# A change to a kernel

A Trainium2 kernel in raw Bass. Each change is traced through the code before it is run; then its result is given, and at the end why.

## The inputs

The reference program's inputs, by name, type and shape:

~~~text
x: float32 [8, 128, 512]
ctx_4096: float32 [8, 128, 512]
mask_BxSxS2_bk0: bool [8, 128, 128]
g_xattn: float32 [1]
g_ffn: float32 [1]
L0_xattn_position_bias: float32 [32, 128, 128]
L0_xattn_ln_weight: float32 [512]
L0_xattn_w_q: float32 [4096, 512]
L0_xattn_w_k: float32 [4096, 512]
L0_xattn_w_v: float32 [4096, 512]
L0_xattn_w_out: float32 [512, 4096]
L0_ffn_base_W: float32 [512, 512]
L0_ffn_base_b: float32 [512]
L0_ffn_router_W: float32 [15, 512]
L0_ffn_router_b: float32 [15]
L0_ffn_A: float32 [8, 16, 512]
L0_ffn_B: float32 [8, 512, 16]
L0_ffn_expert_map: int32 [15]
~~~

## The kernel

This version passes the check below. Parts that the changes do not touch are left out, as marked.

~~~python
from contextlib import ExitStack
import concourse.bass as bass
from concourse import mybir
F32 = mybir.dt.float32
F32R = mybir.dt.float32r
U8 = mybir.dt.uint8
I32 = mybir.dt.int32
ALU = mybir.AluOpType
ACT = mybir.ActivationFunctionType
AX = mybir.AxisListType
P = 128
B, S, D = 8, 128, 512
H, DH = 32, 128
DC = D // P
HALVES = 2
BH = B // HALVES
TH = BH * S
# ... lines 18 to 25 left out
Q32 = S // 32
NR, E, R = 15, 8, 16
ER = E * R
RW = ER + 16
# ... lines 30 to 37 left out
def build(nc, x, ctxT, mask, g_xattn, g_ffn, bias, lnw, wqk, wv, wo, baseT, base_b, loraR, router_b,
          lora_B, expert_map, qk_units, p_rows, out):
    with ExitStack() as ctx:
        def psum(name, shape):
            return ctx.enter_context(nc.psum_tensor(name, shape, F32))
        def sem(name):
            return ctx.enter_context(nc.semaphore(name))
        def sb(name, shape, dt=F32):
            return ctx.enter_context(nc.sbuf_tensor(name, shape, dt))
        def loaded_and_low(name, shape):
            with ExitStack() as until_split:
                raw = until_split.enter_context(nc.sbuf_tensor(f"{name}_raw", shape, F32))
            return raw, sb(f"{name}_lo", shape, F32R)
        c_hi, c_lo = sb("c_hi", [P, 4, 2, TH], F32R), sb("c_lo", [P, 4, 2, TH], F32R)
        acc = sb("acc", [P, B, D])
        maskneg = sb("maskneg", [P, B, S])
        mask8 = sb("mask8", [P, B, S], U8)
        row_bc = sb("row_bc", [P, D])
# ... lines 56 to 66 left out
        rms_in, rms_r = sb("rms_in", [P, 2, BH]), sb("rms_r", [P, 2, BH])
        rb_bc = sb("rb_bc", [P, NR])
        emap = sb("emap", [P, NR], I32)
        emap_f = sb("emap_f", [P, NR])
        eidx = sb("eidx", [P, E], I32)
        eidx_f = sb("eidx_f", [P, E])
        onehot = sb("onehot", [P, E, NR])
        lg = sb("lg", [P, BH, NR])
        lmax, lsum, lrec = sb("lmax", [P, BH]), sb("lsum", [P, BH]), sb("lrec", [P, BH])
        le, probs = sb("le", [P, BH, NR]), sb("probs", [P, BH, NR])
        top8 = sb("top8", [P, BH, 8])
        rest = sb("rest", [P, BH, NR])
        chosen = sb("chosen", [P, BH, NR])
        we = sb("we", [P, BH, E])
        with ExitStack() as first_phase:
            def sb_a(name, shape, dt=F32):
                return first_phase.enter_context(nc.sbuf_tensor(name, shape, dt))
            t_hi, t_lo = sb_a("t_hi", [P, 4, 2, TH], F32R), sb_a("t_lo", [P, 4, 2, TH], F32R)
            x_hi, x_lo = sb_a("x_hi", [P, 3, 2, TH], F32R), sb_a("x_lo", [P, 3, 2, TH], F32R)
            stage = sb_a("stage", [P, 4, 2, TH])
            xn = sb_a("xn", [P, 4, D])
            ct_more = sb_a("ct_more", [P, 2, 2, TH])
            w_raw = sb_a("w_raw", [P, 2, 8, 2 * DH])
            spare_a = sb_a("spare_a", [P, 3, TH])
            w_hi, w_lo = sb_a("w_hi", [P, 2, 7, 2 * DH], F32R), sb_a("w_lo", [P, 2, 7, 2 * DH], F32R)
            U1 = sb_a("U1", [P, TH])
            U2 = sb_a("U2", [P, 2, TH])
            U3 = sb_a("U3", [P, TH])
            unit_out = sb_a("unit_out", [P, 4, TH])
        V = sb("V", [P, 8, HU, DH])
# ... lines 97 to 103 stand in the diff
        bias4 = sb("bias4", [P, 2, HU, S])
        bm = sb("bm", [P, HU, S])
        s_sb, p_exp, p_norm = sb("s_sb", [P, HU, S]), sb("p_exp", [P, HU, S]), sb("p_norm", [P, HU, S])
        out_more = sb("out_more", [P, D])
        y_ring = sb("y_ring", [P, 2, D])
        spare = sb("spare", [P, D])
# ... lines 110 to 121 stand in the diff
        Kb = psum("Kb", [P, D])
        Vb = psum("Vb", [P, D])
        QP = psum("QP", [P, TH])
        Ob = psum("Ob", [P, D])
        ld_w0 = [sem("ld_w0a"), sem("ld_w0b")]
        ld_w = [sem("ld_w0"), sem("ld_w1")]
        ld_c = [[sem(f"ld_c{k}_{c}") for c in range(2)] for k in range(4)]
        ld_x = [sem("ld_xA"), sem("ld_xB")]
        ld_lnw, ld_mask, ld_gate, ld_small = sem("ld_lnw"), sem("ld_mask"), sem("ld_gate"), sem("ld_small")
        ld_bias = sem("ld_bias")
        ld_bb = sem("ld_bb")
        ld_wv, ld_o = ([ld_c[k][c] for k in range(4)] for c in range(2))
        ld_qk = [sem(f"ld_qk{k}") for k in range(4)]
        ld_base, ld_lora, ld_loraB = sem("ld_base"), sem("ld_lora"), sem("ld_loraB")
        ld_x2 = [sem("ld_x2A"), sem("ld_x2B")]
        st = [sem(f"st{i}") for i in range(4)]
        stored = [sem("stored0"), sem("stored1")]
        ident_zero, ident_done, consts_done = sem("ident_zero"), sem("ident_done"), sem("consts_done")
        c_hi_done = [sem(f"c_hi_done{k}") for k in range(4)]
        c_lo_done = [sem(f"c_lo_done{k}") for k in range(4)]
        ct_done, xt_done = sem("ct_done"), sem("xt_done")
        t_hi_done = [sem(f"t_hi_done{k}") for k in range(4)]
        t_lo_done = [sem(f"t_lo_done{k}") for k in range(4)]
        w0_hi, w0_lo, plain_done = sem("w0_hi"), sem("w0_lo"), sem("plain_done")
        s_add, w1_hi, w1_lo, w2_hi, w2_lo = (sem(n) for n in ("s_add", "w1_hi", "w1_lo", "w2_hi", "w2_lo"))
        w1a_hi, w1a_lo = sem("w1a_hi"), sem("w1a_lo")
        m_done = {i: sem(f"m{i}_done") for i in range(1, 8)}
        u1_done, u2_done, u3_done = sem("u1_done"), sem("u2_done"), sem("u3_done")
        c11_done, c12_done, c22_done = sem("c11_done"), sem("c12_done"), sem("c22_done")
        unit_done = [sem(f"unit_done{i}") for i in range(4)]
        bn_done, stats_done, ms_done = sem("bn_done"), sem("stats_done"), sem("ms_done")
        rstd_done, rms_done = sem("rstd_done"), sem("rms_done")
        mean_done, scale_done, centred_done = sem("mean_done"), sem("scale_done"), sem("centred_done")
        hidden_done, xn_done, xt_psum, xev_done = (sem(n) for n in ("hidden_done", "xn_done", "xt_psum", "xev_done"))
        x_hi_done, x_lo_done = sem("x_hi_done"), sem("x_lo_done")
        tanh_done, mask_done, valid_done = sem("tanh_done"), sem("mask_done"), sem("valid_done")
        wv_hi_done, wv_lo_done = sem("wv_hi_done"), sem("wv_lo_done")
        wo_hi_done, wo_lo_done = sem("wo_hi_done"), sem("wo_lo_done")
        scores_done, pv_done = sem("scores_done"), sem("pv_done")
        blocks_done, rows_done = sem("blocks_done"), sem("rows_done")
        pt_done = [sem("pt_done0"), sem("pt_done1")]
        a_hi_done, a_lo_done = sem("a_hi_done"), sem("a_lo_done")
        s_done, exp_done, bm_done = sem("s_done"), sem("exp_done"), sem("bm_done")
        max_done, rinv_done, rscale_done, norm_done = (sem(n) for n in (
            "max_done", "rinv_done", "rscale_done", "norm_done"))
        v_done, v_out = sem("v_done"), sem("v_out")
        o_done, acc_done = sem("o_done"), sem("acc_done")
# ... lines 169 to 175 stand in the diff
        block = ctx.enter_context(nc.Block())
        def reached(eng, s, n):
            if not isinstance(n, int) or n > 0:
                eng.wait_ge(s, n)
        def f32(ap):
            return ap.bitcast(F32)
        def tok(j):
            return slice(j * S, (j + 1) * S)
        def flat(t):
            names = "abcd"[:len(t.shape) - 1]
            return t.ap().rearrange(f"p {' '.join(names)} -> p ({' '.join(names)})")
        X = [flat(Sb)[:, 0:D], flat(Sb)[:, D:2 * D]]
        Y = flat(Ab)[:, 0:D]
        Z = [flat(Ab)[:, D:2 * D], Kb[:, :]]
        C11, C12, C22 = Vb[:, :], Ob[:, :], Ob[:, :]
        xT_bank = QP[:, :]
        ct_raw = [xn[:, 0:2, :], xn[:, 2:4, :], ct_more[:, 0, :, :], ct_more[:, 1, :, :]]
        xt_at = {T1: B11, T3: B12, T2: B22, T4: B21}
        def w_loaded(n):
            return w_raw[:, n % 2, :, :].rearrange("p (a b) n -> p a (b n)", b=2)[:, 0::3, :]
        R11, R21, R12, R22 = range(4)
        plain_bank = [[X[0], Z[0], Ob[:, :], QP[:, :]], [X[1], Y, Z[1], Vb[:, :]]]
        def J(n):
            return n + 1 - PLAIN
        def x_columns(t, j):
            b = tok(j % BH)
            return t[:, 0:2, :, b].rearrange("p k c n -> p (k c) n") if j < BH else t[:, 2, :, b]
        def x_columns_psum(j):
            chunks = xT_bank.rearrange("p (c n) -> p c n", c=DC)
            return chunks if j < BH else chunks[:, 2:4, :]
        def c_tile(t, j, c):
            return t[:, 2 * (j // BH) + c // 2, c % 2, tok(j % BH)]
# ... lines 208 to 218 left out
        def s_bank(u, b):
            return heads(QP[:, :]) if isinstance(u, int) and u < EARLY else heads(flat(Sb)[:, b % 2 * D:b % 2 * D + D])
        def a_bank(b):
            return heads(flat(Ab)[:, b % 2 * D:b % 2 * D + D])
        out_bank = [Ob[:, :], QP[:, :], Ob[:, :], Vb[:, :], Ob[:, :], Vb[:, :], Ob[:, :], Vb[:, :]]
        yT_bank = [QP[:, :], Kb[:, :]] * 3 + [QP[:, :], QP[:, :]]
        RL = [flat(Sb)[:, k * D:k * D + 2 * RW].rearrange("p (i n) -> p i n", i=2) for k in range(2)]
        base_bank = [flat(Ab)[:, 0:D], flat(Ab)[:, D:2 * D], Ob[:, :], Vb[:, :]]
# ... lines 227 to 231 left out
        def _(sp):
            def load_w(n):
                if n - 2 < PLAIN:
                    reached(sp, w0_lo, 3 * (n - 1))
# ... lines 236 to 245 left out
            def load_wv(g, q, k):
                if k == 0:
                    reached(sp, v_done, B * (g - 1))
                sp.dma_start(v_raw[q][:, k, :], wv[g, :, k, :]).then_inc(ld_wv[k], 16)
            def load_wo(g, q, k):
                if k == 0:
                    reached(sp, o_done, B * (g - 1))
# ... lines 253 to 264 left out
            def load_bias(g, q):
                reached(sp, bm_done, B * (g - 1))
# ... lines 267 to 282 left out
            sp.dma_start(row_bc[:, :], lnw.broadcast_to([P, D])).then_inc(ld_lnw, 16)
# ... lines 284 to 288 left out
            for n in range(JOBS + 1):
                if 0 < n and n + 2 < JOBS:
                    load_w(n + 2)
                if n == 14:
                    sp.wait_ge(xn_done, B)
                    sp.dma_start(row_bc[:, :], base_b.broadcast_to([P, D])).then_inc(ld_bb, 16)
                if n == 19:
                    for k in range(4):
                        sp.wait_ge(t_lo_done[k], 2)
                    for k in range(DC):
# ... lines 299 to 332 left out
                load_unit(0, 6)
                load_blocks(0, 2)
                sp.wait_ge(scores_done, 4)
                load_unit(0, 7)
                sp.wait_ge(m_done[4], J(JOBS - 1))
                for k in range(3):
                    load_wv(1, 1, k)
            def group(g, q):
                first, last = (isinstance(g, int) and g == n for n in (0, GROUPS - 1))
                for b in range(4 if first else 0, B):
                    if first and b == 7:
                        for i in range(4):
                            sp.wait_ge(st[i], 16 * JOBS)
                    before = (g, b - 1) if b > 0 else (g - 1, B - 1)
                    store_blocks(*before)
                    if not (last and b >= B - 4):
                        sp.wait_ge(scores_done, B * g + b + 1)
                        load_unit(g + (b + 4) // B, (b + 4) % B)
                    load_blocks(*before)
                    if 1 <= b <= 4 and not last:
                        load_wv(g + 1, 1 - q, b - 1)
                    if b >= 5 and not last:
                        load_wo(g + 1, 1 - q, b - 5)
                    if b == 0:
                        load_wo(g, q, 3)
                    if b == (4 if first else 1) and not last:
                        load_bias(g + 1, 1 - q)
                    if first and b > 3 and b < 7:
                        store((R22, R21, R12)[b - 4], JOBS - 1)
                    if last and b == 0:
# ... lines 363 to 369 stand in the diff
                        sp.dma_start(x_again[:, b % 2, :], x[:, b, :]).then_inc(ld_x2[b % 2], 16)
                    if last and b == 5:
                        sp.wait_ge(o_done, LAST)
                        sp.dma_start(base_raw[:, :, :], baseT).then_inc(ld_base, 16)
            first_units()
            group(0, 0)
            with sp.Fori(0, GROUPS // 2 - 1) as pair:
                for k in range(2):
                    group(2 * pair + 1 + k, 1 - k)
            group(GROUPS - 1, 1)
            store_blocks(GROUPS - 1, B - 1)
            load_blocks(GROUPS - 1, B - 1)
            for j in range(B):
                sp.wait_ge(f_out, j + 1)
                sp.dma_start(out[:, j, :], out_ring[j % 2]).then_inc(stored[j % 2], 16)
            for done in stored:
                sp.wait_ge(done, 16 * (B // 2))
        @block.gpsimd
        def _(pool):
            pool.memset(ident[:, :], 0.0).then_inc(ident_zero, 1)
            pool.memset(half_neg[:, :], -0.5).then_inc(consts_done, 1)
            pool.iota(eidx[:, :], pattern=[[1, E]], base=0, channel_multiplier=0).then_inc(consts_done, 1)
            pool.wait_ge(ident_zero, 1)
            pool.affine_select(out=ident[:, :], in_=ident[:, :], compare_op=ALU.not_equal, fill=1.0,
                               base=0, pattern=[[-1, P]], channel_multiplier=1).then_inc(ident_done, 1)
            pool.wait_ge(consts_done, 2)
            def first_weights_lo(n):
                first = 0
                if n == G + 1:
                    pool.wait_ge(w1a_hi, 1)
# ... lines 400 to 419 left out
            def split_wv_lo(g, q, k):
                pool.wait_ge(wv_hi_done, DC * g + k + 1)
# ... lines 422 to 427 left out
            def bias_and_mask(g, b, q):
                reached(pool, s_done, B * g + b)
                if b == 0:
                    pool.wait_ge(ld_bias, 16 * (g + 1))
                if isinstance(g, int) and g == 0 and b == 0:
                    pool.wait_ge(mask_done, 1)
                pool.tensor_tensor(bm[:, :, :], bias4[:, q, :, :], maskneg[:, b:b + 1, :].broadcast_to([P, HU, S]),
                                   ALU.add).then_inc(bm_done, 1)
            def late_low(n, lo, raw, hi):
                pool.wait_ge(f_w_hi, n + 1)
                pool.tensor_tensor(lo, raw, f32(hi), ALU.subtract).then_inc(f_w_lo, 1)
            def late_root(j):
                h, i = j // BH, j % BH
                pool.wait_ge(f_stat, j + 1)
                pool.tensor_tensor(rstd[:, h, i:i + 1], rstd_in[:, h, i:i + 1], half_neg[:, 0:1],
                                   ALU.pow).then_inc(f_rstd, 1)
            def step(g, b, q):
                t = B * g + b
                first, last = (isinstance(g, int) and g == n for n in (0, GROUPS - 1))
                if last and b == 6:
                    late_root(0)
                if b < B - 1:
                    bias_and_mask(g, b + 1, q)
                elif not last:
                    bias_and_mask(g + 1, 0, 1 - q)
                if b < 3 and not first:
                    split_wo_lo(g, q, b + 1)
                if first and 4 <= b <= 6:
                    for k in ((0,), (1, 2), (3,))[b - 4]:
                        split_wv_lo(1, 1, k)
                elif not first and not last and 3 <= b <= 6:
# ... lines 459 to 468 stand in the diff
                if PLAIN <= n < JOBS - 1:
                    first_weights_lo(n + 1)
                if n in (4, 8):
                    rms_root(n // 8)
                if n in (3, 7):
                    layernorm_root(n // 7)
                if n + 1 < JOBS:
                    last_weights_lo(n + 1)
                if n == G - 1:
                    x_sum_lo(T2)
                if 22 <= n < 22 + DC:
                    split_wv_lo(0, 0, n - 22)
                if 26 <= n < 26 + HU:
                    split_wo_lo(0, 0, n - 26)
            bias_and_mask(0, 0, 0)
            bias_and_mask(0, 1, 0)
            bias_and_mask(0, 2, 0)
            bias_and_mask(0, 3, 0)
            bias_and_mask(0, 4, 0)
            for b in range(4, B):
                step(0, b, 0)
            with pool.Fori(0, GROUPS // 2 - 1) as pair:
                for k in range(2):
                    for b in range(B):
                        step(2 * pair + 1 + k, b, 1 - k)
# ... lines 494 to 500 stand in the diff
            base_low(1)
            late_root(3)
            base_low(2)
            late_root(4)
            base_low(3)
            for j in range(5, B):
                late_root(j)
            pool.wait_ge(f_tb, 1)
            for j in range(B):
                pool.wait_ge(f_x1, j + 1)
                reached(pool, f_out, j - 1)
                if j < 2:
                    pool.wait_ge(exp_done, UNITS)
                    pool.wait_ge(s_done, UNITS)
                pool.tensor_tensor(x1b[j % 2], acc[:, j, :], row_bc[:, :], ALU.add).then_inc(f_x1b, 1)
        @block.scalar
        def _(act):
            def high(dst, src, done):
                act.activation(dst, src, ACT.Copy).then_inc(done, 1)
            def context_hi(k, c):
                act.wait_ge(ld_c[k][c], 16)
                high(c_hi[:, k, c, :], stage[:, k, c, :], c_hi_done[k])
            def plain_first_hi(n):
                if n == 0:
                    act.wait_ge(ld_w0[0], 16)
                else:
                    act.wait_ge(ld_w[1], 16)
                high(w_hi[:, n, A11:S1, :], w_raw[:, n, A11:S1, :], w0_hi)
            def plain_last_hi(n):
                if n == 0:
# ... lines 531 to 557 left out
            def snapshot_1(n):
                act.wait_ge(m_done[1], J(n))
                reached(act, c11_done, J(n) - 1)
                high(U1[:, :], X[n % 2], u1_done)
            def snapshot_2(n):
                act.wait_ge(m_done[6], J(n))
                reached(act, c12_done, J(n) - 2)
                high(U2[:, n % 2, :], X[n % 2], u2_done)
            def snapshot_3(n):
                act.wait_ge(m_done[7], J(n))
                reached(act, c22_done, J(n) - 1)
                high(U3[:, :], X[n % 2], u3_done)
            def unit(i, n, src):
                reached(act, st[i], 16 * n)
                act.activation(unit_out[:, i, :], src, ACT.Copy).then_inc(unit_done[i], 1)
# ... lines 573 to 598 left out
            def x_evict(j):
# ... lines 600 to 603 left out
                    act.wait_ge(t_lo_done[T4], 1)
                act.activation(c_columns(stage, j), xT_bank.rearrange("p (c n) -> p c n", c=DC),
                               ACT.Copy).then_inc(xev_done, 1)
                high(x_columns(x_hi, j), x_columns_psum(j), x_hi_done)
            def x_sum_hi(k, m):
                act.wait_ge(xt_done, {T1: 1, T3: 2, T2: 3, T4: 4}[k])
                act.wait_ge(m_done[m], J(G - 1))
                high(t_hi[:, k, :, :], stage[:, xt_at[k], :, :], t_hi_done[k])
            def split_wv_hi(g, q, k):
                act.wait_ge(ld_wv[k], 16 * (g + 2))
                high(v_hi[q][:, k, :], v_raw[q][:, k, :], wv_hi_done)
            def split_wo_hi(g, q, k):
                act.wait_ge(ld_o[k], 16 * (g + 2))
                high(o_hi[q][:, k, :], o_raw[q][:, k, :], wo_hi_done)
            def attention_hi(u, r):
                act.wait_ge(pv_done, u + 1)
                reached(act, o_done, u - 1)
                high(A_hi[:, r, :, :], a_bank(r), a_hi_done)
            def exponentials(u):
                act.wait_ge(max_done, u + 1)
                reached(act, norm_done, u)
                for i in range(HU):
                    last = act.activation(p_exp[:, i, :], s_sb[:, i, :], ACT.Exp, bias=negmax[:, i:i + 1],
                                          accum_out=rowsum[:, i:i + 1])
                last.then_inc(exp_done, 1)
            def v_evict(u, b):
                act.wait_ge(v_done, u + 1)
                reached(act, pv_done, u - 7)
                act.activation(V[:, b % 8, :, :], heads(v_bank(u, b)), ACT.Copy).then_inc(v_out, 1)
            def late_high(hi, raw):
# ... lines 634 to 639 stand in the diff
                first, last = (isinstance(g, int) and g == n for n in (0, GROUPS - 1))
                if not (first and b < 4):
                    attention_hi(t - 4, b % 2)
                v_evict(t, b)
                if first and b == 6:
                    split_wv_hi(1, 1, 3)
                exponentials(t)
                if b < 3 and not first:
                    split_wo_hi(g, q, b + 1)
                if first and 4 <= b <= 5:
                    for k in ((0,), (1, 2))[b - 4]:
                        split_wv_hi(1, 1, k)
                elif not first and not last and 3 <= b <= 6:
# ... lines 653 to 661 stand in the diff
                if last and b == 7:
                    act.wait_ge(ld_base, 16)
                    late_high(w_base_hi[:, 0, :], base_raw[:, 0, :])
            plain_first_hi(0)
            context_hi(B11, 0)
            context_hi(B11, 1)
            context_hi(B21, 0)
            context_hi(B21, 1)
            plain_last_hi(0)
            for k in (B12, B22):
                context_hi(k, 0)
                context_hi(k, 1)
            plain_first_hi(1)
            plain_last_hi(1)
            plain_unit_out(R11, 0)
            plain_unit_out(R21, 0)
            context_sum_hi(T1)
            plain_unit_out(R12, 0)
            context_sum_hi(T2)
            first_weights_hi(2)
            plain_unit_out(R22, 0)
            context_sum_hi(T3)
            last_weights_hi(2)
            context_sum_hi(T4)
            plain_unit_out(R11, 1)
            plain_unit_out(R21, 1)
            plain_unit_out(R12, 1)
            for n in range(PLAIN, JOBS + 1):
                if n > PLAIN:
                    snapshot_3(n - 1)
# ... lines 692 to 735 left out
                if 22 <= n < 22 + DC:
# ... lines 737 to 757 left out
            def hw_hi(h):
                act.wait_ge(f_hwt, h + 1)
                reached(act, f_base, BH * h)
                high(hwT_hi, hwT_bank, f_hwhi)
            attention_hi(UNITS - 4, 0)
            for k in (1, 2, 3):
                late_high(w_base_hi[:, k, :], base_raw[:, k, :])
# ... lines 765 to 780 left out
        def _(dve):
            def low(dst, src, hi, done):
                dve.tensor_tensor(dst, src, f32(hi), ALU.subtract).then_inc(done, 1)
            def context_lo(k, c):
                dve.wait_ge(c_hi_done[k], c + 1)
                low(c_lo[:, k, c, :], stage[:, k, c, :], c_hi[:, k, c, :], c_lo_done[k])
# ... lines 787 to 794 left out
            def context_sum(k, a, b, after):
# ... lines 796 to 798 left out
                reached(dve, ct_done, after)
# ... lines 800 to 853 left out
            def normed(j):
# ... lines 855 to 861 left out
                reached(dve, xt_psum, j - 3)
# ... lines 863 to 867 left out
            def x_sum(k, a, b, before):
                dve.wait_ge(xev_done, B)
                reached(dve, xt_done, before)
# ... lines 871 to 899 left out
            def scores(u, b):
                reached(dve, exp_done, u)
# ... lines 902 to 909 left out
            def normalise(u, b):
# ... lines 911 to 916 left out
                reached(dve, blocks_done, u)
                scale = rscale[:, :].rearrange("p (b o) -> p b o", o=1).broadcast_to([P, HU, S])
                dve.tensor_tensor(p_norm[:, :, :], p_exp[:, :, :], scale, ALU.mult).then_inc(norm_done, 1)
            def transpose_blocks(u, b):
                dve.wait_ge(norm_done, u + 1)
                reached(dve, rows_done, 16 * (u - 1))
                reached(dve, pv_done, u - 3)
# ... lines 924 to 948 left out
            def y(j):
                h, i = j // BH, j % BH
                dve.wait_ge(f_rstd, j + 1)
                reached(dve, f_yt, j - 1)
                dve.tensor_scalar(y_ring[:, j % 2, :], acc[:, j, :], mv[:, h, i, 0:1], rstd[:, h, i:i + 1],
                                  ALU.subtract, ALU.mult).then_inc(f_y, 1)
            def y_lo(j):
                dve.wait_ge(f_yhi, j + 1)
                low(c_columns(c_lo, j), yT_bank[j].rearrange("p (c n) -> p c n", c=DC), c_columns(c_hi, j), f_ylo)
# ... lines 958 to 1039 left out
                if n == 14:
                    x_sum(T3, B22, B12, 1)
                    x_sum(T2, B22, B11, 2)
                if n == 15:
                    x_sum(T4, B21, B22, 3)
                if n > PLAIN:
                    c12(n - 1)
                if n == JOBS - 1:
                    scores(0, 0)
                    normalise(0, 0)
                    transpose_blocks(0, 0)
                if n == 19:
                    mask_valid()
                if n == 20:
                    mask_negative()
                if n == 21:
                    gated_base_b()
                if n == 22:
                    router_constants()
            normalise(2, 2)
            transpose_blocks(2, 2)
            scores(3, 3)
            normalise(3, 3)
            transpose_blocks(3, 3)
            for b in range(4, B):
                step(0, b, 0)
            with dve.Fori(0, GROUPS // 2 - 1) as pair:
                for k in range(2):
                    for b in range(B):
                        step(2 * pair + 1 + k, b, 1 - k)
            for b in range(B):
# ... lines 1071 to 1077 stand in the diff
                top = lmax[:, :].rearrange("p (b o) -> p b o", o=1).broadcast_to([P, BH, NR])
                dve.tensor_tensor(lg[:, :, :], lg[:, :, :], top, ALU.subtract).then_inc(f_lg, 1)
            def route(h):
                dve.wait_ge(f_exp, h + 1)
                tick(dve.tensor_reduce(lsum[:, :], le[:, :, :], AX.X, ALU.add))
                tick(dve.reciprocal(lrec[:, :], lsum[:, :]))
                inv = lrec[:, :].rearrange("p (b o) -> p b o", o=1).broadcast_to([P, BH, NR])
                tick(dve.tensor_tensor(probs[:, :, :], le[:, :, :], inv, ALU.mult))
                for i in range(BH):
                    ins = dve.max(top8[:, i, :], probs[:, i, :])
                tick(ins)
                for i in range(BH):
                    ins = dve.match_replace(rest[:, i, :], top8[:, i, :], probs[:, i, :], 0.0)
                tick(ins)
                tick(dve.tensor_tensor(chosen[:, :, :], probs[:, :, :], rest[:, :, :], ALU.subtract))
                sel = chosen[:, :, :].rearrange("p i (a n) -> p i a n", a=1).broadcast_to([P, BH, E, NR])
                one = onehot[:, :, :].rearrange("p (a e) n -> p a e n", a=1).broadcast_to([P, BH, E, NR])
                tick(dve.tensor_tensor(picked, sel, one, ALU.mult))
                tick(dve.tensor_reduce(we[:, :, :], picked, AX.X, ALU.add))
                reached(dve, f_hwt, h)
                dve.wait_ge(blocks_done, UNITS)
                for i in range(BH):
                    w = we[:, i, :].rearrange("p (e o) -> p e o", o=1).broadcast_to([P, E, R])
                    ins = dve.tensor_tensor(hw[:, i, :].rearrange("p (e r) -> p e r", e=E),
                                            RL[i // 2][:, i % 2, 0:ER].rearrange("p (e r) -> p e r", e=E), w, ALU.mult)
                ins.then_inc(f_hw, 1)
            def hw_lo(h):
                dve.wait_ge(f_hwhi, h + 1)
                low(hwT_lo, hwT_bank, hwT_hi, f_hwlo)
            def result(j):
                dve.wait_ge(f_base, j + 1)
                dve.wait_ge(f_x1b, j + 1)
                reached(dve, stored[j % 2], 16 * (j // 2))
# ... lines 1111 to 1157 left out
        def _(pe):
            def product(dst, w_hi, w_lo, m_hi, m_lo, start, stop):
                pe.matmul(dst, w_lo, m_hi, start=start, stop=False)
                pe.matmul(dst, w_hi, m_lo, start=False, stop=False)
                return pe.matmul(dst, w_hi, m_hi, start=False, stop=stop)
# ... lines 1163 to 1170 left out
            def kept(n, k):
                if n < G:
                    return c_hi[:, k, :, :], c_lo[:, k, :, :]
# ... lines 1174 to 1180 left out
            def plain(n):
                for i, (m, half) in enumerate(((0, 0), (1, 0), (0, 1), (1, 1))):
# ... lines 1183 to 1186 left out
                    for pair in range(2):
                        a, k = ((A11, A12), (S1, A22))[m][pair], 2 * half + pair
                        for c in range(2):
# ... lines 1190 to 1192 left out
                            last = product(plain_bank[n][i], w_hi[:, n, a, cols], w_lo[:, n, a, cols],
                                           c_hi[:, k, c, :], c_lo[:, k, c, :], pair == 0 and c == 0,
# ... lines 1195 to 1207 left out
            def m2(n):
                if n == PLAIN:
                    pe.wait_ge(unit_done[R21], PLAIN)
                reached(pe, c11_done, J(n) - 1)
# ... lines 1212 to 1239 left out
            def x_transpose(j):
# ... lines 1241 to 1244 left out
                reached(pe, xev_done, j)
                reached(pe, x_lo_done, j)
                for c in range(DC):
# ... lines 1248 to 1250 left out
            def v_half(u, g, b, q, k):
                if k == 0:
                    reached(pe, v_out, u - 1)
                    if b == 0:
                        pe.wait_ge(wv_lo_done, DC * (g + 1))
# ... lines 1256 to 1259 left out
                for c in (2 * k, 2 * k + 1):
                    made = product(v_bank(u, b), c_tile(c_hi, b, c), c_tile(c_lo, b, c),
                                   v_hi[q][:, c, :], v_lo[q][:, c, :], c == 0, c == DC - 1)
                if k == 1:
                    made.then_inc(v_done, 1)
            def out_half(u, g, b, q, k):
                late = isinstance(g, int) and g == GROUPS - 1
                if k == 0:
# ... lines 1268 to 1278 left out
                    else:
                        reached(pe, acc_done, u - 1)
                for h in (2 * k, 2 * k + 1):
                    made = product(out_bank[b] if late else o_bank(b), A_hi[:, b % 2, h, :], A_lo[:, b % 2, h, :],
# ... lines 1283 to 1287 left out
                    out_half(LAST + b, GROUPS - 1, b, 1, k)
            def scores(u, g, b):
                pe.wait_ge(ld_qk[b % 4], 16 * (B // 4 * g + b // 4 + 1))
                if not isinstance(u, int) or u >= 2 * EARLY or u == 1:
                    pe.wait_ge(s_done, 1 if isinstance(u, int) and u == 1 else u - 1)
                if isinstance(u, int) and EARLY <= u < 2 * EARLY:
                    pe.wait_ge(unit_done[R21], JOBS + u - EARLY - 1)
                for h in range(HU):
                    last = pe.matmul(s_bank(u, b)[:, h, :], qk[:, b % 4, h, 1, :], qk[:, b % 4, h, 0, :],
                                     start=True, stop=True)
                last.then_inc(scores_done, 1)
            def apply_probs(u, g, b):
                pe.wait_ge(pt_done[b % 2], 16 * Q32 * (B // 2) * g + 16 * Q32 * (b // 2 + 1))
                pe.wait_ge(v_out, u + 1)
                reached(pe, a_lo_done, u - 1)
                if isinstance(u, int) and u == 0:
                    pe.wait_ge(c12_done, J(JOBS - 1))
                for h in range(HU):
                    last = pe.matmul(a_bank(b)[:, h, :].rearrange("p (i r) -> p i r", i=Q32), V[:, b, h, :],
                                     pT[:, b % 4, :, h, :], start=True, stop=True)
                last.then_inc(pv_done, 1)
            def y_transpose(j):
                pe.wait_ge(f_y, j + 1)
                if j == 0:
                    pe.wait_ge(f_x1, 2)
                elif j == 1:
                    pe.wait_ge(v_out, UNITS)
                else:
                    pe.wait_ge(f_ylo, 7 if j == 7 else j - 1)
                for c in range(DC):
                    last = pe.transpose(yT_bank[j][:, c * P:(c + 1) * P], y_ring[:, j % 2, c * P:(c + 1) * P],
# ... lines 1319 to 1335 stand in the diff
                before = (t - 5, g, b - 5, q) if b >= 5 else (t - 5, g - 1, b + 3, 1 - q)
                after = (t + 1, g, b + 1, q) if b < B - 1 else (t + 1, g + 1, 0, 1 - q)
                ends = last and b == B - 1
                scores(t, g, b)
                if not ends:
                    v_half(*after, 0)
                if not (first and b < 5):
                    out_half(*before, 0)
                if not ends:
                    v_half(*after, 1)
                if not (first and b < 5):
                    out_half(*before, 1)
                apply_probs(t - 3, *((g, b - 3) if b >= 3 else (g - 1, b + 5)))
            for n in range(PLAIN):
                plain(n)
            for n in range(PLAIN, JOBS):
                m1(n)
                m2(n)
                if n > PLAIN:
                    m4(n - 1)
                if n == JOBS - 1:
                    m3(n - 1)
                    scores(0, 0, 0)
                m6(n)
                if n > PLAIN and n < JOBS - 1:
                    m3(n - 1)
                m5(n)
                m7(n)
                if 5 <= n < 5 + B:
                    x_transpose(n - 5)
            scores(1, 0, 1)
            v_half(0, 0, 0, 0, 0)
            m4(JOBS - 1)
            v_half(0, 0, 0, 0, 1)
            m3(JOBS - 1)
            scores(2, 0, 2)
            v_half(1, 0, 1, 0, 0)
            v_half(1, 0, 1, 0, 1)
            scores(3, 0, 3)
            for b in (2, 3):
                v_half(b, 0, b, 0, 0)
                v_half(b, 0, b, 0, 1)
            apply_probs(0, 0, 0)
            v_half(4, 0, 4, 0, 0)
            v_half(4, 0, 4, 0, 1)
            for b in range(4, B):
                step(0, b, 0)
            with pe.Fori(0, GROUPS // 2 - 1) as pair:
                for k in range(2):
                    for b in range(B):
                        step(2 * pair + 1 + k, b, 1 - k)
# ... lines 1387 to 1393 stand in the diff
                if j in (2, 3):
                    pe.wait_ge(f_x1, 5 + j)
                reached(pe, f_out, j - BH + 1)
                for c in range(DC):
                    product(base_bank[j % BH], c_tile(c_hi, j, c), c_tile(c_lo, j, c),
                            w_base_hi[:, c, :], w_base_lo[:, c, :], c == 0, False)
            def hw_transpose(h):
                pe.wait_ge(f_hw, h + 1)
                pe.wait_ge(f_ylo, 6)
                reached(pe, f_hwlo, h)
                for i in range(BH):
                    last = pe.transpose(hwT_bank[:, tok(i)], hw[:, i, :], ident[:, :])
                last.then_inc(f_hwt, 1)
# ... lines 1407 to 1413 stand in the diff
            apply_probs(UNITS - 3, GROUPS - 1, B - 3)
            y_transpose(0)
            late_out(4)
            apply_probs(UNITS - 2, GROUPS - 1, B - 2)
            y_transpose(1)
            lora_and_router(0)
            late_out(5)
            apply_probs(UNITS - 1, GROUPS - 1, B - 1)
            y_transpose(2)
            lora_and_router(1)
            late_out(6)
            y_transpose(3)
            lora_and_router(2)
            late_out(7)
            y_transpose(4)
            lora_and_router(3)
            base(0)
# ... lines 1431 to 1448 stand in the diff
            base(6)
            lora_out(4)
            lora_out(5)
            base(7)
            lora_out(6)
            lora_out(7)
_INPUTS = ["x", "ctxT", "mask", "g_xattn", "g_ffn", "bias", "lnw", "wqk", "wv", "wo", "baseT", "base_b",
           "loraR", "router_b", "lora_B", "expert_map"]
def kernel(x, ctx_4096, mask_BxSxS2_bk0, g_xattn, g_ffn, L0_xattn_position_bias, L0_xattn_ln_weight,
           L0_xattn_w_q, L0_xattn_w_k, L0_xattn_w_v, L0_xattn_w_out, L0_ffn_base_W, L0_ffn_base_b,
           L0_ffn_router_W, L0_ffn_router_b, L0_ffn_A, L0_ffn_B, L0_ffn_expert_map):
    import numpy as np
    import concourse.bacc as bacc
    from concourse.bass_utils import run_bass_kernel_spmd
    def by_chunk(w):
        return np.asarray(w).reshape(-1, DC, P).transpose(2, 1, 0)
    def heads(w, n):
        return np.asarray(w).reshape(H // n, n * DH, DC, P).transpose(0, 3, 2, 1)
    def head_pairs(w):
        a = heads(w, 1).reshape(G, 2, P, 2, 2 * DH)
        return np.stack([a[:, 0, :, 0], a[:, 0, :, 1], a[:, 1, :, 1], a[:, 1, :, 0]], axis=2)
    def token_blocks(c):
        return by_chunk(c).reshape(P, 2, 2, HALVES, TH).transpose(0, 3, 1, 2, 4).reshape(P, 4, 2, TH)
    given = {
        "x": np.asarray(x).transpose(1, 0, 2),
        "ctxT": token_blocks(np.asarray(ctx_4096).reshape(B * S, D)),
        "mask": np.asarray(mask_BxSxS2_bk0).transpose(1, 0, 2),
        "g_xattn": np.asarray(g_xattn).reshape(1, 1),
        "g_ffn": np.asarray(g_ffn).reshape(1, 1),
        "bias": np.asarray(L0_xattn_position_bias).reshape(GROUPS, HU, S, S).transpose(0, 2, 1, 3),
        "lnw": np.asarray(L0_xattn_ln_weight).reshape(1, D),
        "wqk": np.concatenate([head_pairs(L0_xattn_w_k), head_pairs(L0_xattn_w_q)], axis=0),
        "wv": heads(L0_xattn_w_v, HU),
        "wo": np.asarray(L0_xattn_w_out).reshape(D, GROUPS, HU, DH).transpose(1, 3, 2, 0),
        "baseT": by_chunk(L0_ffn_base_W),
        "base_b": np.asarray(L0_ffn_base_b).reshape(1, D),
        "loraR": np.concatenate([by_chunk(np.asarray(L0_ffn_A).reshape(ER, D)), by_chunk(L0_ffn_router_W),
                                 np.zeros((P, DC, 1), np.float32)], axis=2),
        "router_b": np.asarray(L0_ffn_router_b).reshape(1, NR),
        "lora_B": np.asarray(L0_ffn_B).transpose(0, 2, 1).reshape(ER, D),
# ... lines 1489 to 1494 left out
    args.append(nc.dram_tensor("qk_units", (2 * GROUPS, P, BH, 2 * HU, S), F32, kind="Internal").ap())
    args.append(nc.dram_tensor("p_rows", (2, P, Q32, HU * 32), F32, kind="Internal").ap())
    args.append(nc.dram_tensor("out", (P, B, D), F32, kind="ExternalOutput").ap())
# ... lines 1498 to 1500 left out
~~~

## The check

Each version is built for the chip and then run in the instruction-level simulator with its race detector on. The run must end, and the outputs must be finite and agree with the reference within bounds. A version can fail by a data race, a semaphore race, a deadlock, NaN or inf, wrong values, a read of memory that it has not written, or a refusal by the build. The simulator fills memory that was never written with NaN and refuses most reads of bytes that still belong to an earlier tile. The race detector takes semaphore waits and drains, with what follows from them, as order. Queue order serves between TensorE's matmuls and transposes, except in the row-tile case below; on another engine it does not order a compute instruction's write after an earlier compute instruction's read, whatever the distance. It also counts as data races, when nothing orders them, two engines on one PSUM bank and 32-partition quadrant, reads included; two matmuls from different row tiles of one tiling mode into one bank and quadrant; and two Pool instructions in which different Q7 cores both read or both write the same 16 partitions, the cores being counted from each operand's start partition. A wait on an engine's compute instruction covers its earlier compute instructions. Most reads of SBUF or PSUM bytes last written under another tensor's name are refused, padding included.

## Change 1, to the kernel above

~~~diff
--- before.py
+++ after.py
@@ -97,7 +97,7 @@
         v_hi1, (v_raw1, v_lo1) = sb("v_hi1", [P, DC, HU * DH], F32R), loaded_and_low("v1", [P, DC, HU * DH])
         o_hi1, (o_raw1, o_lo1) = sb("o_hi1", [P, HU, D], F32R), loaded_and_low("o1", [P, HU, D])
         hwT_hi, hwT_lo = (sb(n, [P, BH * S], F32R)[:, :] for n in ("hwT_hi", "hwT_lo"))
-        unused = sb("unused", [P, 2, D])
+        y_cols01 = sb("y_cols01", [P, 2, DC, S])
         v_hi0, (v_raw0, v_lo0) = sb("v_hi0", [P, DC, HU * DH], F32R), loaded_and_low("v0", [P, DC, HU * DH])
         o_hi0, (o_raw0, o_lo0) = sb("o_hi0", [P, HU, D], F32R), loaded_and_low("o0", [P, HU, D])
         qk = sb("qk", [P, 4, HU, 2, S])
@@ -109,13 +109,14 @@
         spare = sb("spare", [P, D])
         p_blocks, pT = sb("p_blocks", [P, 2, Q32, HU, 32]), sb("pT", [P, 4, Q32, HU, 32])
         x_again = sb("x_again", [P, 2, D])
+        y_cols23 = sb("y_cols23", [P, 2, DC, S])
+        y_cols = [t[:, k, :, :] for t in (y_cols01, y_cols23) for k in range(2)]
         A_hi, A_lo = sb("A_hi", [P, 2, HU, S], F32R), sb("A_lo", [P, 2, HU, S], F32R)
         v_raw, v_hi, v_lo = [v_raw0, v_raw1], [v_hi0, v_hi1], [v_lo0, v_lo1]
         o_raw, o_hi, o_lo = [o_raw0, o_raw1], [o_hi0, o_hi1], [o_lo0, o_lo1]
         picked = spare[:, 0:BH * E * NR].rearrange("p (i e n) -> p i e n", i=BH, e=E)
         base_raw, w_base_hi, w_base_lo = o_raw0, o_hi0, o_lo0
-        loraR_raw, loraR_hi, loraR_lo = (v[:, 0:2, :].rearrange("p c n -> p (c n)")[:, 0:DC * RW].rearrange(
-            "p (c n) -> p c n", c=DC) for v in (v_raw0, v_hi0, v_lo0))
+        loraR_all = v_raw0[:, 0:2, :].rearrange("p c n -> p (c n)")[:, 0:DC * RW].rearrange("p (c n) -> p c n", c=DC)
         loraB_raw, w_loraB_hi, w_loraB_lo = v_raw0[:, 2, :], v_hi0[:, 2, :], v_lo0[:, 2, :]
         Sb = psum("Sb", [P, BH, 2, S])
         Ab = psum("Ab", [P, BH, 2, S])
@@ -169,7 +170,7 @@
         f_w_hi, f_w_lo = sem("f_w_hi"), sem("f_w_lo")
         f_u, f_x1, f_bn, f_mv = sem("f_u"), sem("f_x1"), sem("f_bn"), sem("f_mv")
         f_stat, f_rstd, f_y = sem("f_stat"), sem("f_rstd"), sem("f_y")
-        f_yt, f_yhi, f_ylo = sem("f_yt"), sem("f_yhi"), sem("f_ylo")
+        f_yt, f_ycols, f_yhi, f_ylo = sem("f_yt"), sem("f_ycols"), sem("f_yhi"), sem("f_ylo")
         f_rl, f_lg, f_chain, f_exp = sem("f_rl"), sem("f_lg"), sem("f_chain"), sem("f_exp")
         f_hw, f_hwt, f_hwhi, f_hwlo = sem("f_hw"), sem("f_hwt"), sem("f_hwhi"), sem("f_hwlo")
         f_base, f_x1b, f_out, f_tb = sem("f_base"), sem("f_x1b"), sem("f_out"), sem("f_tb")
@@ -363,7 +364,7 @@
                         for j in range(2):
                             sp.dma_start(x_again[:, j, :], x[:, j, :]).then_inc(ld_x2[j], 16)
                         sp.wait_ge(v_done, LAST)
-                        sp.dma_start(loraR_raw, loraR).then_inc(ld_lora, 16)
+                        sp.dma_start(loraR_all, loraR).then_inc(ld_lora, 16)
                         sp.dma_start(loraB_raw, lora_B).then_inc(ld_loraB, 16)
                     if last and b >= 2:
                         sp.wait_ge(f_u, b - 1)
@@ -459,10 +460,8 @@
                     split_wv_lo(g + 1, 1 - q, b - 3)
                 if not last and b == 7:
                     split_wo_lo(g + 1, 1 - q, 0)
-                if last and b == 3:
-                    late_low(0, loraR_lo, loraR_raw, loraR_hi)
                 if last and b == 4:
-                    late_low(1, w_loraB_lo, loraB_raw, w_loraB_hi)
+                    late_low(0, w_loraB_lo, loraB_raw, w_loraB_hi)
             for n in range(PLAIN - 1, JOBS):
                 if n == G:
                     x_sum_lo(T3)
@@ -494,7 +493,7 @@
             for b in range(B):
                 step(GROUPS - 1, b, 1)
             def base_low(k):
-                late_low(2 + k, w_base_lo[:, k, :], base_raw[:, k, :], w_base_hi[:, k, :])
+                late_low(1 + k, w_base_lo[:, k, :], base_raw[:, k, :], w_base_hi[:, k, :])
             late_root(1)
             base_low(0)
             late_root(2)
@@ -634,6 +633,9 @@
                 high(hi, raw, f_w_hi)
             def y_hi(j):
                 act.wait_ge(f_yt, j + 1)
+                reached(act, f_rl, j - 3)
+                act.activation(y_cols[j % 4], yT_bank[j].rearrange("p (c n) -> p c n", c=DC),
+                               ACT.Copy).then_inc(f_ycols, 1)
                 high(c_columns(c_hi, j), yT_bank[j].rearrange("p (c n) -> p c n", c=DC), f_yhi)
             def step(g, b, q):
                 t = B * g + b
@@ -653,9 +655,6 @@
                     split_wv_hi(g + 1, 1 - q, b - 3)
                 if not last and b == 7:
                     split_wo_hi(g + 1, 1 - q, 0)
-                if last and b == 3:
-                    act.wait_ge(ld_lora, 16)
-                    late_high(loraR_hi, loraR_raw)
                 if last and b == 4:
                     act.wait_ge(ld_loraB, 16)
                     late_high(w_loraB_hi, loraB_raw)
@@ -1071,7 +1070,7 @@
                 step(GROUPS - 1, b, 1)
             def logits(h):
                 for k in range(2):
-                    dve.wait_ge(f_rl, 2 * h + k + 1)
+                    dve.wait_ge(f_rl, BH * h + 2 * k + 2)
                     bc = rb_bc[:, :].rearrange("p (a n) -> p a n", a=1).broadcast_to([P, 2, NR])
                     tick(dve.tensor_tensor(lg[:, 2 * k:2 * k + 2, :], RL[k][:, :, ER:ER + NR], bc, ALU.add))
                 tick(dve.tensor_reduce(lmax[:, :], lg[:, :, :], AX.X, ALU.max))
@@ -1319,17 +1318,16 @@
                                         ident[:, :])
                 last.then_inc(f_yt, 1)
             def lora_and_router(j):
-                pe.wait_ge(f_w_lo, 1)
                 if j == 0:
+                    pe.wait_ge(ld_lora, 16)
                     pe.wait_ge(s_done, UNITS)
                 if j == BH:
                     pe.wait_ge(f_hw, 1)
-                pe.wait_ge(f_ylo, j + 1)
+                pe.wait_ge(f_ycols, j + 1)
                 for c in range(DC):
-                    last = product(RL[j % BH // 2][:, j % 2, :], c_tile(c_hi, j, c), c_tile(c_lo, j, c),
-                                   loraR_hi[:, c, :], loraR_lo[:, c, :], c == 0, c == DC - 1)
-                if j % 2:
-                    last.then_inc(f_rl, 1)
+                    last = pe.matmul(RL[j % BH // 2][:, j % 2, :], y_cols[j % 4][:, c, :], loraR_all[:, c, :],
+                                     start=c == 0, stop=c == DC - 1)
+                last.then_inc(f_rl, 1)
             def step(g, b, q):
                 t = B * g + b
                 first, last = (isinstance(g, int) and g == n for n in (0, GROUPS - 1))
@@ -1387,7 +1385,7 @@
             for b in range(B):
                 step(GROUPS - 1, b, 1)
             def base(j):
-                pe.wait_ge(f_w_lo, 6)
+                pe.wait_ge(f_w_lo, 5)
                 pe.wait_ge(f_ylo, j + 1)
                 if j == 0:
                     pe.wait_ge(a_lo_done, UNITS)
@@ -1407,7 +1405,7 @@
             def lora_out(j):
                 i = j % BH
                 pe.wait_ge(f_hwlo, j // BH + 1)
-                pe.wait_ge(f_w_lo, 2)
+                pe.wait_ge(f_w_lo, 1)
                 product(base_bank[i], hwT_hi[:, tok(i)], hwT_lo[:, tok(i)], w_loraB_hi, w_loraB_lo,
                         False, True).then_inc(f_base, 1)
             late_out(3)
@@ -1431,18 +1429,14 @@
             y_transpose(5)
             base(1)
             y_transpose(6)
+            base(2)
             hw_transpose(0)
-            base(2)
-            lora_out(0)
-            lora_out(1)
+            base(3)
+            for j in range(BH):
+                lora_out(j)
             y_transpose(7)
-            lora_and_router(4)
-            lora_and_router(5)
-            base(3)
-            lora_out(2)
-            lora_out(3)
-            lora_and_router(6)
-            lora_and_router(7)
+            for j in range(BH, B):
+                lora_and_router(j)
             base(4)
             base(5)
             hw_transpose(1)
~~~

### Trace

1. Hunks in order.
 - Allocation: `unused` becomes `y_cols01` with the same 4 KiB. `y_cols23`, 4 KiB, goes in between `x_again` and `A_hi, A_lo`. `loraR_hi/lo` vanish and `loraR_all` is a view of `v_raw0[:, 0:2]`.
 - Semaphores: `f_ycols` is added.
 - SP: the loraR load goes into `loraR_all`.
 - Pool: `late_low` for loraR is dropped and its indices drop by one.
 - ACT: `y_hi` also copies `yT_bank[j]` to `y_cols[j % 4]`; the loraR high split is dropped.
 - DVE: `logits` waits `BH * h + 2 * k + 2`.
 - PE: `lora_and_router` becomes four plain fp32 matmuls with `f_rl` per j; the `f_w_lo` thresholds drop to 5 and 1; the tail is reordered.

2. `f_rl`. It now rises to 8, one per j. `logits` waits 2, 4 for h=0 and 6, 8 for h=1, and `RL[k]` holds j=2k, 2k+1 of the half. For h=1, `if j == BH: pe.wait_ge(f_hw, 1)` places the rewrite after `route(0)` has read every RL slice. While DVE reads bank 0 after count 2, PE writes bank 1. Closed.

3. `y_cols` reuse. `reached(act, f_rl, j - 3)` asks for 1 at j=4 and 4 at j=7, which is the matmul of j-4. PE reads after `pe.wait_ge(f_ycols, j + 1)`. The transpose bank is rewritten after `f_ylo` j-1 (7 for j=7). `y_lo` waits `f_yhi`, a later ACT instruction than the copy, so the extra PSUM read is covered. Closed.

4. Operands. `y_cols[j % 4][:, c, :]` is [128, 128] and `loraR_all[:, c, :]` is [128, 144]. Both are fp32 in SBUF, as in the `scores` matmuls. The output is 144 columns in one bank, and 4·144 = 576 fits in 1024. `start=c == 0` clears has-written bits over the bank (the Trainium skill, PSUM), but the neighbouring j has finished its group by then. Legal.

5. `loraR_all` bytes. `loaded_and_low` releases the raw tensor before allocating the low one, so `v_raw0` and `v_lo0` share bytes. The DMA waits `v_done` LAST, the last group uses q=1, and the only later low write is to `v_lo0[:, 2, :]`. Chunks 0 and 1 keep the name `v_raw0`. `pe.wait_ge(ld_lora, 16)` at j=0 covers the read. Closed.

6. `f_w` counts. loraB is now increment 1 and the four base chunks are 2 to 5. `base` waits 5, `lora_out` waits 1, and `late_low(1 + k)` waits `f_w_hi` 2+k. Consistent.

7. Tail order. `base(3)` now precedes `y_transpose(7)`; it needs `f_x1` 8, `f_ylo` 4 and `f_w_lo` 5. `late_out(7)` and transposes 0 to 6 stand before it on PE. `lora_out` still runs j=0..7, so `f_base` keeps its meaning. The complete DVE and ACT tails are left out, but no printed line closes a cycle.

8. Space. The stack after `first_phase` reuses its bytes. First phase in KiB: t 32, x 24, stage 16, xn 8, ct_more 8, w_raw 16, spare_a 6, w_hi/lo 28, U1 2, U2 4, U3 2, unit_out 8, total 154. The second phase (HU=4, since `v_raw0[:, 2, :]` takes a D-wide row) had 148 and now has 152. The peak stays 154. No refusal for space.

9. The same sum raises a question: the insertion moves `A_hi, A_lo`; what do they now cover? First-phase offsets: U2 140–144, U3 144–146, unit_out 146–154, with R11 146–148, R21 148–150, R12 150–152, R22 152–154. Second-phase offsets: V 0–16, v1 set 16–32, o1 set 32–48, hwT 48–52, y_cols01 52–56, v0 set 56–72, o0 set 72–88, qk 88–104, bias4 104–108, bm to 110, s/p tiles to 116, out_more to 118, y_ring to 122, spare to 124, p_blocks to 128, pT to 136, x_again to 140. Before the change A_hi was 140–144 (U2) and A_lo 144–148 (U3 and unit_out R11). Now y_cols23 is 140–144, A_hi is 144–148 (U3, R11) and A_lo is 148–152: slot 0 covers R21 exactly and slot 1 covers R12.

10. When are R21 and R12 of the last job finished with? In SP `group(0, 0)`: `if first and b > 3 and b < 7: store((R22, R21, R12)[b - 4], JOBS - 1)`. R21 is stored at b=5 and R12 at b=6, and their completion is awaited only at b=7 (`sp.wait_ge(st[i], 16 * JOBS)`). The body of `store` is left out, but `unit` fills `unit_out[:, i, :]` after `reached(act, st[i], 16 * n)`, so `st[i]` is the release of slot i and the store is its reader. The old layout left R21, R12 and R22 uncovered.

11. When is A_lo written? ACT runs `attention_hi(t - 4, b % 2)` from b=4, so unit 0 is split in step 4 into slot 0 and unit 1 in step 5 into slot 1. The waits are `pv_done` u+1 and `o_done`; none mentions `st`. The low half for unit 0 follows `a_hi_done`, and PE needs it for `out_half` of unit 0 in step 5. Nothing printed holds that write until R21 is stored.

12. Which side comes first? SP at b=5 runs `store_blocks(0, 4)`, waits `scores_done` 6 and runs `load_blocks(0, 4)` before it stores R21. The blocks of unit 4 leave DVE in its step 4, after `normalise(4)`, which needs `exponentials(4)`; ACT queues those after `attention_hi(0)`. The low split for unit 0 is therefore ready before the blocks of unit 4. DVE's step body is left out, so its exact place there is unprinted. If it stands ahead of `transpose_blocks(4)`, the blocks' wait orders the write before the store, and no race is reported. In either case the store comes after a round of DMA traffic. It then reads bytes last written as `A_lo`. R12 repeats this one step later with slot 1.

13. A_hi slot 0 over U3 and slot 1 over R11 are also new overlaps. The last `c22` and the R11 store lie in omitted lines, so they remain open. y_cols23 over U2 is written only at the end, after the `st` waits.

14. Weighing. The router rewrite itself holds. The moved `A_lo` overwrites unit_out R21 and R12 before SP stores them in group 0, far ahead of any tail code. The likely first sign is the simulator refusing the store's read of `unit_out`, since those bytes then belong to `A_lo`. Should the DVE order leave the two accesses unordered, the same overlap would be reported as a data race; that is the second choice.

Verdict before the run: it reads memory that it has not written, or goes out of bounds (chance of passing: 6 in 100).

### Result

The version failed with a data race.

~~~text
RaceCondition: Single-core race (core 0)
READ(unit_out) without proper synchronization with prior op WRITE(A_lo) which is DVE instruction #337, but this READ is only synchronized with DVE instructions through #327. The current op is SDMA packets on HWDGE queue of SP (qSPDynamicHW) engines 0,1,2,3,4,5,6,7,8,9,10,11,12,13,14,15 (#226 on engine 0).
Prior Instruction I-3848 : DVE TensorTensor wait:S[a_hi_done]>=3 out=[dt.float32r@A_lo_set:[[1024, 128], [1, 512]]] in=[dt.float32@Ab_set:[[1024, 128], [1, 512]], dt.float32@A_hi_set:[[1024, 128], [1, 512]]] op=AluOpType.subtract  update:S[a_lo_done]++1
Current Instruction I-470 :  SP DMACopy wait:S[unit_done1]>=32 out=[dt.float32@qk_units_set+7340928:[[1024, 512], [1, 1], [1, 128]]] in=[dt.float32@unit_out_set+512:[[2048, 128], [128, 4], [1, 128]]] queue=qSPDynamicHW mode=Copy oob_is_err=True cce_op=AluOpType.bypass single_packet=False ant_dge_precooked=False  update:S[st1]+=16
~~~

## Trying a fix

Steps 9 to 12 found this: `unit_out_set+512` is R21, the last store of slot 1 (`unit_done1>=32`), and `A_lo` slot 0 lies on it. `a_hi_done>=3` makes DVE #337 unit 2's split. Allocating `y_cols23` after `A_hi, A_lo` restores their old offsets and also clears R12.

~~~diff
--- before.py
+++ after.py
@@ -110,7 +110,7 @@
         p_blocks, pT = sb("p_blocks", [P, 2, Q32, HU, 32]), sb("pT", [P, 4, Q32, HU, 32])
         x_again = sb("x_again", [P, 2, D])
+        A_hi, A_lo = sb("A_hi", [P, 2, HU, S], F32R), sb("A_lo", [P, 2, HU, S], F32R)
         y_cols23 = sb("y_cols23", [P, 2, DC, S])
         y_cols = [t[:, k, :, :] for t in (y_cols01, y_cols23) for k in range(2)]
-        A_hi, A_lo = sb("A_hi", [P, 2, HU, S], F32R), sb("A_lo", [P, 2, HU, S], F32R)
         v_raw, v_hi, v_lo = [v_raw0, v_raw1], [v_hi0, v_hi1], [v_lo0, v_lo1]
         o_raw, o_hi, o_lo = [o_raw0, o_raw1], [o_hi0, o_hi1], [o_lo0, o_lo1]
~~~

A_hi returns to 140–144 KiB and A_lo to 144–148, as in the passing kernel. `y_cols23` takes 148–152, over R21 and R12, but ACT first writes it for j=2 in the tail, long after SP's `st` waits and the loads that follow them. The total stays 152, below the 154 peak. The remaining risk is a second fault in the reordered tail, above all `base(3)` ahead of `hw_transpose(0)`'s partners in left-out DVE lines; that seems unlikely. Chance of passing: 83 in 100.

The patched version passed the check.

The run confirms that moving `y_cols23` behind `A_hi, A_lo` removes the race and that no second fault shows in the reordered tail; the patched version was not run on a chip. The patch cures the fault and adds no wait. It gives up nothing of the change, whose other hunks no run tested alone. That ACT writes `y_cols23` long after SP's `st` waits rests partly on left-out load lines.

## Why change 1 failed

The rule that decides, from the check and the message, is that between DVE and an SP DMA only semaphore waits and drains, with what follows from them, count as order. Before the change no wait guarded R21 and R12 against attention data: nothing written during group 0 lay on them.

A chip could be harmed: by the Trainium skill's overview the engines run in parallel and unsynchronised access is a real hazard, and the store could copy attention data into `qk_units` (not run).

The trace in hindsight. Steps 9 to 11 found the overlap and the missing order; steps 12 and 14 chose the wrong outcome. Step 12 says that if the split stands ahead of `transpose_blocks(4)`, "no race is reported". It tested only unit 0 and assumed that ordering this one write settles slot 0.

The slot is reused every second unit through `attention_hi(t - 4, b % 2)`. Running the loop on to b=6 gives unit 2 in slot 0. Its high half waits for `pv_done` 3 and `o_done` 1; `apply_probs(2)` and `out_half` of unit 0 stand in PE step 5. The inputs likely come from `load_blocks(0, 2)` and the loads of `first_units`, none behind the R21 store. A second write to the slot is thus open even if unit 0's is ordered, so a race was the firmer forecast. Whether unit 0's write was among the covered DVE instructions is likely, but the message does not name it.

The A_hi overlaps left open in step 13 are absent in the patched version. There A_lo covers U3 and R11, as in the kernel above.

To carry over. When a new buffer shifts later ones over reused bytes, map each moved slot onto what lay there, and test every early trip that writes the slot, not only the first, against the last read of the old contents.
